# A change to a kernel

A Trainium2 kernel in raw Bass. Each change is traced through the code before it is run; then its result is given, and at the end why.

## The inputs

From the reference program:

~~~python
kernel_name = 'mk_adaln_d1_jaxref_r4_26d60f'
~~~

The reference program's inputs, by name, type and shape:

~~~text
L0_attn_X: float32 [2, 1024, 512]
L0_attn_W_in: float32 [512, 1536]
L0_attn_b_in: float32 [1536]
L0_attn_W_out: float32 [512, 512]
L0_attn_b_out: float32 [512]
L0_attn_gamma: float32 [512]
L0_attn_beta: float32 [512]
L0_ffn_gate_w: float32 [512, 8]
L0_ffn_w_gate: float32 [8, 512, 352]
L0_ffn_w_up: float32 [8, 512, 352]
L0_ffn_w_down: float32 [8, 352, 512]
L0_ffn_sw_gate: float32 [512, 704]
L0_ffn_sw_up: float32 [512, 704]
L0_ffn_sw_down: float32 [704, 512]
L0_c: float32 [2, 512]
L0_wmod: float32 [512, 3072]
~~~

## The kernel

This version passes the check below. Parts that the changes do not touch are left out, as marked.

~~~python
import numpy as np
import concourse.bass as bass
from concourse import mybir
from contextlib import ExitStack
F32, F32R, I32 = mybir.dt.float32, mybir.dt.float32r, mybir.dt.int32
ALU, ACT, AX = mybir.AluOpType, mybir.ActivationFunctionType, mybir.AxisListType
P = 128
B, S, D = 2, 1024, 512
T = B * S
NT = T // P
GT = 4
GN = GT * P
NG = T // GN
DC = D // P
ROT = D // 2
EPS = 1e-5
E, H, HS = 8, 352, 704
SM = [min(P, HS - P * m) for m in range(-(-HS // P))]
RM = [min(P, H - P * m) for m in range(-(-H // P))]
NS, NR = len(SM), len(RM)
# ... lines 21 to 23 left out
COLS = ROUNDS * E * CT
TCOLS = COLS + CT
# ... lines 26 to 36 stand in the diff
    def dram(name, shape, dt=F32):
        return nc.dram_tensor(name, shape, dt, kind="Internal").ap()
    mod_d = dram("mod_d", [B, 6 * D])
    base_d = dram("base_d", [T, D])
# ... lines 41 to 44 left out
    with ctx:
        ctx.enter_context(nc.allow_non_contiguous_dma(reason="vectors of a few hundred values"))
        def sem(name):
            return ctx.enter_context(nc.semaphore(name))
        def region(stack):
            return lambda name, shape, dt=F32: stack.enter_context(nc.sbuf_tensor(name, shape, dt))
        sb = region(ctx)
        with ExitStack() as r_phase:
            al = region(r_phase)
# ... lines 54 to 59 stand in the diff
            wkv = al("wkv", [P, 2, 2, DC, D], F32R)
            cos = al("cos", [P, S])
            sin = al("sin", [P, S])
            sq = al("sq", [P, 2, GN])
# ... lines 64 to 67 left out
        bc_c = sb("bc_c", [P, B, D])
        bc_ga = sb("bc_ga", [P, B, D])
        bc_gb = sb("bc_gb", [P, B, D])
        bout, mabs = bc_gb[:, 0, :], bc_gb[0:B, 1, :]
        ident = sb("ident", [P, P])
# ... lines 73 to 76 left out
        scT = sb("scT", [P, DC, B])
        gb_col = sb("gb_col", [P, 2, DC])
        b_col = sb("b_col", [P, 3, DC])
# ... lines 80 to 82 left out
        mv = sb("mv", [P, GT, 2])
        ve = sb("ve", [P, GT])
        rs = sb("rs", [P, GT])
# ... lines 86 to 88 left out
        gw = sb("gw", [P, DC, E])
# ... lines 90 to 92 left out
        gi = sb("gi", [P, 2, CT], I32)
        si = sb("si", [P, 2, CT], I32)
        wc = sb("wc", [P, 2, 2, CT])
# ... lines 96 to 102 stand in the diff
                atmp = al1("atmp", [P, 2, GN])
                kv = al1("kv", [P, 5, GN])
                rk = al1("rk", [P, 2, GN])
                rv = al1("rv", [P, 2, GN])
                mrow = al1("mrow", [B, D])
            qa = al("qa", [P, 2, DC, GN], F32R)
            tmp = al("tmp", [P, DC, GN])
            stage = al("stage", [P, 2, 2 * D])
            rows = al("rows", [P, GT, D])
            hx = al("hx", [P, GT, D])
        with ExitStack() as s_phase:
            al = region(s_phase)
# ... lines 115 to 142 left out
            ewst = al("ewst", [P, 2, NR * D])
            tab = al("tab", [P, TCOLS, 2], I32)
# ... lines 145 to 168 stand in the diff
        w_mm, a_done, a_ready = sem("w_mm"), sem("a_done"), sem("a_ready")
        q_mm, qa_hi, qa_lo, y_mm = sem("q_mm"), sem("qa_hi"), sem("qa_lo"), sem("y_mm")
        base_in = [sem(f"base_in{j}") for j in range(GT)]
        x2_ready, h2_half, h2_ready = sem("x2_ready"), sem("h2_half"), sem("h2_ready")
        x2_out = [sem(f"x2_out{j}") for j in range(GT)]
        h2_out = [sem(f"h2_out{j}") for j in range(GT)]
        t2_mm, t2_hi, t2_lo, lg_mm = sem("t2_mm"), sem("t2_hi"), sem("t2_lo"), sem("lg_mm")
# ... lines 176 to 180 left out
        s_gu_mm, s_silu, s_mul, s_hi, s_lo = sem("s_gu_mm"), sem("s_silu"), sem("s_mul"), sem("s_hi"), sem("s_lo")
# ... lines 182 to 186 left out
        idx_ready, picked_in = sem("idx_ready"), sem("picked_in")
        wc_ready, gs_ready, gsel_ready = sem("wc_ready"), sem("gs_ready"), sem("gsel_ready")
        rt_mm, rt_hi, rt_lo = sem("rt_mm"), sem("rt_hi"), sem("rt_lo")
        gu_mm, r_silu, r_mul, r_hi, r_lo = sem("gu_mm"), sem("r_silu"), sem("r_mul"), sem("r_hi"), sem("r_lo")
        down_mm, y_ready, y_out, added = sem("down_mm"), sem("y_ready"), sem("y_out"), sem("added")
# ... lines 192 to 205 stand in the diff
                return [(sd[0:SM[m], part, m, :], src[0:SM[m], (m % 2) * D:(m % 2 + 1) * D]) for m in (2 * h, 2 * h + 1)]
            ks = slice(2 * h, 2 * h + 2)
# ... lines 208 to 210 left out
            dst = wq[:, part, ks, :] if w == "Q" else wkv[:, part, w == "V", ks, :]
            return [(dst[:, :, 0:ROT].rearrange("p k (two f) -> p k two f", two=2),
                     src[:, :, 0:ROT].rearrange("p k (f two) -> p k two f", two=2)),
                    (dst[:, :, ROT:D], src[:, :, ROT:D])]
        block = ctx.enter_context(nc.Block())
# ... lines 216 to 229 stand in the diff
                    sp.dma_start(dst[:, 0:HS], src).then_inc(piece_in[n % 2], 16)
                    return
                if w == "sdown":
                    at = 2 * h * P
                    dst = dst.rearrange("p (k n) -> p k n", k=2)
# ... lines 235 to 241 left out
                dst = dst.rearrange("p (k n) -> p k n", k=2)
                if w == "O" and h == 0:
                    src = W_out[0:ROT, :].rearrange("(p k) n -> p k n", k=2)
                elif w == "O":
                    src = W_out[half, :].rearrange("(k p) n -> p k n", k=2)
# ... lines 247 to 323 stand in the diff
                sp.dma_start(rows[:, j, :], tile_rows(base_d, t)).then_inc(base_in[j], 16)
            for t in range(GT):
# ... lines 326 to 328 left out
            for g in range(NG):
# ... lines 330 to 335 left out
                for j in range(GT):
# ... lines 337 to 339 left out
                    sp.wait_ge(h2_ready, t + 1)
                    sp.dma_start(tile_rows(h2_d, t), hx[:, j, :]).then_inc(h2_out[j], 16)
# ... lines 342 to 347 stand in the diff
                if t >= 2:
                    sp.wait_ge(s_out[t % 2], 16 * (t // 2))
                sp.wait_ge(x2_out[t % GT], 16 * (t // GT + 1))
                sp.dma_start(xrow[:, t % 2, :], tile_rows(x2_d, t)).then_inc(x2_in[t % 2], 16)
# ... lines 352 to 356 left out
            def load_expert(w, par, pieces=range(3)):
                e = w % E if isinstance(w, int) else sp.snap(w % E)
                before = None if isinstance(w, int) else [sp.snap(3 * w + q - 1) for q in range(3)]
                for q in pieces:
                    slot = (par + q) % 2
# ... lines 362 to 365 left out
                    if q < 2:
                        src = (w_gate, w_up)[q][bass.ds(e, 1), :, :].rearrange("e (k p) n -> p (e k) n", p=P)
                        dst = ewst[:, slot, 0:DC * H].rearrange("p (k n) -> p k n", k=DC)
                        sp.dma_start(dst, src).then_inc(ew_in[q], 16)
                    else:
                        full = H // P
                        dst = ewst[:, slot, 0:full * D].rearrange("p (k n) -> p k n", k=full)
# ... lines 373 to 396 left out
        def _(pool):
            steps = [0]
            def link(ins):
                steps[0] += 1
                ins.then_inc(pool_step, 1)
                pool.wait_ge(pool_step, steps[0])
# ... lines 403 to 410 left out
            pool.affine_select(out=upper[:, :], in_=ones[:, :], compare_op=ALU.is_gt, fill=0.0,
                               base=0, pattern=[[1, P]], channel_multiplier=-1).then_inc(consts, 1)
# ... lines 413 to 443 stand in the diff
                link(pool.tensor_tensor(kv[:, 3, :], kv[:, 3, :], cos[:, at], ALU.mult))
                link(pool.tensor_tensor(kv[:, 3, :], kv[:, 2, :], kv[:, 3, :], ALU.add))
                pool.tensor_tensor(kv[:, 2, :], rv[:, 0, :], rv[:, 1, :], ALU.subtract).then_inc(v_turned, 1)
            def token_weights(g):
                pool.wait_ge(nrm_ready, g + 1)
                if g:
# ... lines 450 to 465 stand in the diff
                norm_power(2 * NG + g)
                for j in range(GT):
                    pool.wait_ge(h2_half, GT * g + j + 1)
                    pool.tensor_tensor(hx[:, j, :], hx[:, j, :], bc_s[:, g // 2, :], ALU.add).then_inc(h2_ready, 1)
# ... lines 470 to 517 left out
        def _(act):
            def split_hi(n):
                w, h = PIECES[n]
                arrived(act, n)
                for dst, src in split_views(n, 0):
                    last = nc.scalar.activation(dst, src, ACT.Copy)
                last.then_inc(hi_done, 1)
# ... lines 525 to 535 left out
            def copy_kv(g, n):
                i, m = KV_ORDER[n]
                N = 8 * g + n
                act.wait_ge(kv_mm, N + 1)
                if n < 4 and g:
                    act.wait_ge(a_done, DC * g)
                if n >= 4:
                    act.wait_ge(prod, DC * g + (1, 2, 2, 3)[n - 4])
                bias = b_col[:, i, m:m + 1]
                src = bank[KV_BANKS[n % 4]][:, :]
                nc.scalar.activation(kv[:, KV_SLOT[n], :], src, ACT.Identity, bias=bias).then_inc(kv_copied, 1)
                if N >= 2:
                    act.wait_ge(sq_mm, N - 1)
                nc.scalar.activation(sq[:, n % 2, :], src, ACT.Square, bias=bias).then_inc(sq_ready, 1)
            act.wait_ge(c_in, 16 * B)
# ... lines 551 to 568 stand in the diff
                for m in range(DC):
                    act.wait_ge(q_mm, DC * g + m + 1)
                    if g == 0:
                        act.wait_ge(t_lo, NT)
# ... lines 573 to 580 stand in the diff
                    nc.scalar.activation(qa[:, 0, m, :], src, ACT.Identity, **col).then_inc(qa_hi, 1)
            def transposed2(g):
                for k in range(DC):
                    n = DC * g + k
                    act.wait_ge(t2_mm, n + 1)
                    src = bank[T2_BANKS[k % 2]][:, :]
                    if k == 0:
                        act.wait_ge(qa_lo, DC * (g + 1))
                    nc.scalar.activation(tmp[:, k, :], src, ACT.Copy)
                    nc.scalar.activation(xt[:, g, 0, k, :], src, ACT.Copy).then_inc(t2_hi, 1)
# ... lines 591 to 604 left out
            def shared(g):
                for m in range(NS):
                    s_silu_of(g, m)
                    if m:
                        s_hi_of(g, m - 1)
                    if g == 0 and m >= 3:
                        split_hi(25 + m)
                s_hi_of(g, NS - 1)
# ... lines 613 to 656 left out
            act.wait_ge(a_done, NT)
            act.wait_ge(sq_mm, 8 * NG)
            scaled_q(0)
# ... lines 660 to 670 stand in the diff
            shared(2)
# ... lines 672 to 695 left out
        def _(dve):
            steps = [0]
            def link(ins):
                steps[0] += 1
                ins.then_inc(dve_step, 1)
                dve.wait_ge(dve_step, steps[0])
            def split_lo(n):
                i = SPLITS.index(PIECES[n])
                arrived(dve, n)
                dve.wait_ge(hi_done, i + 1)
                his = split_views(n, 0)
                for (dst, src), (hi, _) in zip(split_views(n, 1), his):
                    last = dve.tensor_tensor(dst, src, hi.bitcast(F32), ALU.subtract)
# ... lines 709 to 715 stand in the diff
                    dve.wait_ge(mod_out, 16 * i)
                if w in ("sa", "sb"):
                    dve.tensor_copy(row, src).then_inc(mod_row, 1)
                elif w in ("ca", "cb"):
                    dve.tensor_scalar_add(row, src, 1.0).then_inc(mod_row, 1)
                else:
                    link(dve.tensor_copy(row, src))
                    link(dve.scalar_tensor_tensor(mabs, row, -1.0, row, ALU.mult, ALU.max))
                    dve.tensor_scalar(row, row, 0.0, 2.0, ALU.is_ge, ALU.mult)
# ... lines 725 to 731 stand in the diff
                for j in range(GT):
# ... lines 733 to 751 stand in the diff
                for j in range(GT):
                    last = dve.tensor_tensor(hx[:, j, :], hx[:, j, :], bc_c[:, b, :], ALU.mult)
                link(last)
# ... lines 755 to 765 stand in the diff
                    dve.tensor_tensor(xt[:, g, 1, k, :], atmp[:, k % 2, :], xt[:, g, 0, k, :].bitcast(F32),
                                      ALU.subtract).then_inc(t_lo, 1)
# ... lines 768 to 783 left out
            def sum_products(g):
                dve.wait_ge(w_mm, g + 1)
                dve.wait_ge(prod, DC * (g + 1))
                for m in range(DC):
                    weighted = kv[:, (0, 1, 2, 4)[m], :]
                    dve.tensor_tensor_reduce(out=weighted, in0=weighted,
                                             in1=bank[W_BANK][:, :], scale=1.0, scalar=0.0, op0=ALU.mult,
                                             op1=ALU.add, accum_out=a_part[:, g, m:m + 1]).then_inc(a_done, 1)
            def finish_a(b):
                n = NG // B
                dve.wait_ge(a_done, DC * n * (b + 1))
# ... lines 795 to 810 stand in the diff
                    finish_a(0)
# ... lines 812 to 815 left out
                    second_norm(g + 1)
# ... lines 817 to 859 stand in the diff
                dve.wait_ge(s_silu, n + 1)
                dve.tensor_tensor(gbuf[n % 3][0:r, :], gbuf[n % 3][0:r, :], bank[UP_BANKS[m % 2]][0:r, :], ALU.mult)\
                    .then_inc(s_mul, 1)
# ... lines 863 to 868 left out
            def shared(g):
                for m in range(NS):
                    s_mul_of(g, m)
                    if m:
                        s_lo_of(g, m - 1)
                    if g == 0 and m >= 3:
                        split_lo(25 + m)
                s_lo_of(g, NS - 1)
# ... lines 877 to 953 left out
            def expert_lo(w, par, q):
# ... lines 955 to 961 left out
                for r, a, z, at in parts:
                    last = dve.tensor_tensor(ew[par][0:r, 1, a:z], ewst[0:r, slot, at:at + z - a],
# ... lines 964 to 999 left out
            dve.wait_ge(bc_in, 16 * 5)
# ... lines 1001 to 1015 stand in the diff
            top_two()
            shared(1)
# ... lines 1018 to 1050 left out
        def _(pe):
            def product3(dst, a, b, first, last):
                nc.tensor.matmul(dst, a[0], b[0], start=first, stop=False)
                nc.tensor.matmul(dst, a[0], b[1], start=False, stop=False)
                return nc.tensor.matmul(dst, a[1], b[0], start=False, stop=last)
            def mod_matmul(i):
                w = MODS[i]
# ... lines 1058 to 1069 stand in the diff
                pe.wait_ge(xn_ready, GT * (g + 1))
                for k in range(DC):
                    n = DC * g + k
                    if n >= 2:
# ... lines 1074 to 1089 stand in the diff
                last.then_inc(kv_mm, 1)
            def square_sums(g, n):
# ... lines 1092 to 1097 left out
                                            ones[:, 0:1], start=n == 0 and j == 0, stop=n == 7 and j == GT - 1,
                                            skip_group_check=True)
# ... lines 1100 to 1106 stand in the diff
                    last = nc.tensor.matmul(bank[W_BANK][:, j * P:(j + 1) * P], wtok[:, j:j + 1].to_broadcast([P, P]),
                                            ident[:, :], start=True, stop=True)
                last.then_inc(w_mm, 1)
            def q_matmul(g, chunks=range(DC)):
                for m in chunks:
                    n = DC * g + m
                    if n >= 3:
                        pe.wait_ge(qa_hi, n - 2)
                    for k in range(DC):
                        last = product3(bank[Q_BANKS[n % 3]][:, :], [wq[:, s, k, m * P:(m + 1) * P] for s in range(2)],
                                        [xt[:, g, s, k, :] for s in range(2)], k == 0, k == DC - 1)
# ... lines 1118 to 1126 stand in the diff
                    kv_matmul(g, n)
                    if n == 0 and g:
# ... lines 1129 to 1148 stand in the diff
                    if n >= 2:
                        pe.wait_ge(s_mul, n - 1)
                    for i, to in enumerate((GATE_BANKS, UP_BANKS)):
                        for k in range(DC):
                            last = product3(bank[to[m % 2]][0:r, :], [sgu[:, s, i, k, m * P:m * P + r] for s in range(2)],
                                            [xt[:, g, s, k, :] for s in range(2)], k == 0, k == DC - 1)
                    last.then_inc(s_gu_mm, 1)
# ... lines 1156 to 1181 left out
            def expert_gate_up(u, par):
                for c in range(2 * NR):
# ... lines 1184 to 1189 left out
                    for i, to in enumerate((GATE_BANKS, UP_BANKS)):
                        for k in range(DC):
                            col = (i * DC + k) * H + m * P
# ... lines 1193 to 1195 left out
            def expert_down(u, par):
                pe.wait_ge(ew_lo, 3 * u + 3)
                for j in range(CT):
# ... lines 1199 to 1203 left out
                    for m in range(NR):
                        r, col = RM[m], 2 * DC * H + m * D
                        last = product3(bank[DOWN_BANKS[(par + j) % 2]][:, :],
# ... lines 1207 to 1228 stand in the diff
                    if n >= 2:
                        pe.wait_ge(t2_hi, n - 1)
                    for j in range(GT):
# ... lines 1232 to 1237 stand in the diff
                    for k in range(DC):
# ... lines 1239 to 1246 stand in the diff
                    if g == NG - 1:
                        pe.wait_ge(t2_lo, NT)
# ... lines 1249 to 1291 left out
~~~

## The check

Each version is built for the chip and then run in the instruction-level simulator with its race detector on. The run must end, and the outputs must be finite and agree with the reference within bounds. A version can fail by a data race, a semaphore race, a deadlock, NaN or inf, wrong values, a read of memory that it has not written, or a refusal by the build. The simulator fills memory that was never written with NaN and refuses most reads of bytes that still belong to an earlier tile.

## Change 1, to the kernel above

~~~diff
--- before.py
+++ after.py
@@ -26,11 +26,12 @@
 HALF = CAP // 2
 EW = 2 * DC * H + NR * D
 MOD = ["sa", "ca", "ga", "sb", "cb", "gb"]
-WEIGHTS = ["sa", "ca", "K", "V", "ga", "sb", "cb", "Q", "O", "gb"]
+WEIGHTS = ["sa", "ca", "K", "V", "ga", "sb", "cb", "gb", "Q", "O"]
 PIECES = [(w, h) for w in WEIGHTS for h in range(2)]
 PIECES += [(w, k) for k in range(DC) for w in ("sgate", "sup")]
 PIECES += [("sdown", k) for k in range(NS // 2)]
 MODS = [w for w in WEIGHTS if w in MOD]
+EARLY = 8
 SPLITS = [p for p in PIECES if p[0] not in MOD]
 def build(nc, X, W_in, b_in, W_out, b_out, gamma, beta, gate_w, w_gate, w_up, w_down,
           sw_gate, sw_up, sw_down, c, wmod, cos_t, sin_t, out):
@@ -54,6 +55,10 @@
             ew0 = al("ew0", [P, 2, EW], F32R)
             ht0 = al("ht0", [P, 2, DC, CAP], F32R)
             picked = al("picked", [P, CT, D])
+        with ExitStack() as start:
+            al = region(start)
+            al("xt_head", [P, NG // 2, 2 * DC * GN])
+            early = al("early", [P, EARLY, 2 * D])
         xt = sb("xt", [P, NG, 2, DC, GN], F32R)
         with ExitStack() as a1_phase:
             al = region(a1_phase)
@@ -96,7 +101,13 @@
         begin = sb("begin", [P, 5])
         with ExitStack() as a_phase:
             al = region(a_phase)
+            with ExitStack() as a1_phase:
+                rows1 = region(a1_phase)("rows1", [P, GT, D])
             wq = al("wq", [P, 2, DC, D], F32R)
+            with ExitStack() as a1_phase:
+                al1 = region(a1_phase)
+                xn = al1("xn", [P, GT, D])
+                hb = al1("hb", [P, 2, D])
             wo = al("wo", [P, 2, DC, D], F32R)
             with ExitStack() as a1_phase:
                 al1 = region(a1_phase)
@@ -145,24 +156,26 @@
             w01 = al("w01", [P, 2, TCOLS])
             gidx = al("gidx", [P, TCOLS], I32)
         gbuf = [a[:, 0, :] for a in (bc_s, bc_c, bc_ga)]
-        modrow = [mrow[:, :]] * 5 + [sq[0:B, 0, :]]
+        a1_rows = (rows, rows1)
+        ygate = bc_gb
         bank = [ctx.enter_context(nc.psum_tensor(f"bank{i}", [P, GN], F32)) for i in range(8)]
         T_BANKS, KV_BANKS, NORM_BANK, W_BANK = (0, 1), (2, 3, 4, 5), 6, 7
         GATE_BANKS, UP_BANKS, DOWN_BANKS, RT_BANKS = (2, 4), (3, 5), (6, 7), (0, 1)
         Q_BANKS, Y_BANKS, T2_BANKS, LG_BANK = (2, 3, 4), (6, 7), (0, 5), 1
         consts = sem("consts")
-        small_in = sem("small_in")
+        small_in, bias_in, table_in = sem("small_in"), sem("bias_in"), sem("table_in")
         c_in = sem("c_in")
         sc_ready = sem("sc_ready")
+        early_in = [sem(f"early_in{i}") for i in range(EARLY)]
         piece_in = [sem(f"piece_in{i}") for i in range(2)]
         mod_mm, mod_row, mod_out, bc_in = sem("mod_mm"), sem("mod_row"), sem("mod_out"), sem("bc_in")
         bout_in = sem("bout_in")
         hi_done, lo_done = sem("hi_done"), sem("lo_done")
-        x_in = [sem(f"x_in{j}") for j in range(GT)]
+        x_in = [sem(f"x_in{j}") for j in range(2 * GT)]
         dve_step, pool_step, act_step = sem("dve_step"), sem("pool_step"), sem("act_step")
         ve_ready, rs_ready = sem("ve_ready"), sem("rs_ready")
         h_ready, h_read, base_ready = sem("h_ready"), sem("h_read"), sem("base_ready")
-        base_out = [sem(f"base_out{j}") for j in range(GT)]
+        base_out = [sem(f"base_out{j}") for j in range(2 * GT)]
         xn_ready, t_mm, t_hi, t_lo = sem("xn_ready"), sem("t_mm"), sem("t_hi"), sem("t_lo")
         kv_mm, kv_copied, sq_ready, sq_mm = sem("kv_mm"), sem("kv_copied"), sem("sq_ready"), sem("sq_mm")
         v_turned, prod, nrm_ready, w_ready = sem("v_turned"), sem("prod"), sem("nrm_ready"), sem("w_ready")
@@ -192,14 +205,19 @@
         ew, ht = (ew0, ew1), (ht0, ht1)
         EW_PART = [(0, DC * H), (DC * H, 2 * DC * H), (2 * DC * H, EW)]
         def arrived(eng, n):
-            eng.wait_ge(piece_in[n % 2], 16 * (n // 2 + 1 + (n == len(PIECES) - 1)))
+            if n < EARLY:
+                return eng.wait_ge(early_in[n], 16)
+            n -= EARLY
+            eng.wait_ge(piece_in[n % 2], 16 * (n // 2 + 1 + (n == len(PIECES) - EARLY - 1)))
+        def piece_slot(n):
+            return early[:, n, :] if n < EARLY else stage[:, n % 2, :]
         def tile_rows(ap, t):
             return ap[t * P:(t + 1) * P, :]
         KV_ORDER = [(0, 0), (0, 1), (1, 0), (1, 1), (0, 2), (1, 2), (0, 3), (1, 3)]
         KV_SLOT = [0, 1, 2, 3, 2, 3, 4, 3]
         def split_views(n, part):
             w, h = PIECES[n]
-            src = stage[:, n % 2, :]
+            src = piece_slot(n)
             if w in ("sgate", "sup"):
                 return [(sgu[:, part, w == "sup", h, :], src[:, 0:HS])]
             if w == "sdown":
@@ -216,14 +234,15 @@
         @block.sync
         def _(sp):
             def load_piece(n):
-                if n >= 2:
+                if n >= EARLY + 2:
                     w, h = PIECES[n - 2]
                     if w in MOD:
                         sp.wait_ge(mod_mm, 2 * MODS.index(w) + h + 1)
                     else:
                         sp.wait_ge(lo_done, SPLITS.index(PIECES[n - 2]) + 1)
                 w, h = PIECES[n]
-                dst = stage[:, n % 2, :]
+                dst = piece_slot(n)
+                arrives = early_in[n] if n < EARLY else piece_in[n % 2]
                 half = slice(2 * h * P, 2 * (h + 1) * P)
                 if w in ("sgate", "sup"):
                     src = (sw_gate if w == "sgate" else sw_up)[h * P:(h + 1) * P, :]
@@ -247,77 +266,85 @@
                 else:
                     col = D * ("Q", "K", "V").index(w) if w in "QKV" else D * MOD.index(w)
                     src = (W_in if w in "QKV" else wmod)[half, col:col + D].rearrange("(k p) n -> p k n", k=2)
-                sp.dma_start(dst, src).then_inc(piece_in[n % 2], 16)
+                sp.dma_start(dst, src).then_inc(arrives, 16)
             def load_x(t):
-                if t >= GT:
-                    sp.wait_ge(base_out[t % GT], 16 * (t // GT))
-                sp.dma_start(rows[:, t % GT, :], tile_rows(X, t)).then_inc(x_in[t % GT], 16)
+                slot, g = t % (2 * GT), t // GT
+                if g >= 2:
+                    sp.wait_ge(base_out[slot], 16 * (g // 2))
+                sp.dma_start(a1_rows[g % 2][:, t % GT, :], tile_rows(X, t)).then_inc(x_in[slot], 16)
             def store_base(t):
+                slot, g = t % (2 * GT), t // GT
                 sp.wait_ge(base_ready, t + 1)
-                sp.dma_start(tile_rows(base_d, t), rows[:, t % GT, :]).then_inc(base_out[t % GT], 16)
+                sp.dma_start(tile_rows(base_d, t), a1_rows[g % 2][:, t % GT, :]).then_inc(base_out[slot], 16)
             def store_mod(i):
                 col = D * MOD.index(MODS[i])
                 sp.wait_ge(mod_row, i + 1)
-                sp.dma_start(mod_d[:, col:col + D], modrow[i]).then_inc(mod_out, 16)
+                sp.dma_start(mod_d[:, col:col + D], mrow[:, :]).then_inc(mod_out, 16)
             def spread_mod(i):
                 w = MODS[i]
                 col = D * MOD.index(w)
                 sp.wait_ge(mod_out, 16 * (i + 1))
                 dst = {"sa": bc_s, "ca": bc_c, "ga": bc_ga, "sb": bc_s, "cb": bc_c, "gb": bc_gb}[w]
-                if w in ("sb", "cb", "gb"):
+                if w in ("sb", "cb"):
                     sp.wait_ge(h_ready, NT)
+                if w == "gb":
                     sp.wait_ge(h_read, NT)
+                    sp.wait_ge(x2_ready, NT)
                 sp.dma_start(dst[:, :, :], mod_d[:, col:col + D].partition_broadcast(P)).then_inc(bc_in, 16)
             for b in range(B):
                 sp.dma_start(cT[:, :, b], c[b, :].rearrange("(k p) -> p k", p=P)).then_inc(c_in, 16)
-            for n in range(2):
+            for n in range(4):
                 load_piece(n)
             for t in range(GT):
                 load_x(t)
-            for n in range(2, 4):
+            for n in range(4, EARLY):
                 load_piece(n)
             sp.dma_start(gb_col[:, 0, :], gamma.rearrange("(k p) -> p k", p=P)).then_inc(small_in, 16)
             sp.dma_start(gb_col[:, 1, :], beta.rearrange("(k p) -> p k", p=P)).then_inc(small_in, 16)
-            for i, part in enumerate((1, 2, 0)):
-                seg = b_in[part * D:(part + 1) * D]
-                sp.dma_start(b_col[:, i, 0:2], seg[0:ROT].rearrange("(p k) -> p k", k=2)).then_inc(small_in, 16)
-                sp.dma_start(b_col[:, i, 2:4], seg[ROT:D].rearrange("(k p) -> p k", p=P)).then_inc(small_in, 16)
-            sp.dma_start(gw[:, :, :], gate_w.rearrange("(k p) e -> p k e", p=P)).then_inc(small_in, 16)
-            sp.dma_start(cos[:, :], cos_t).then_inc(small_in, 16)
-            sp.dma_start(sin[:, :], sin_t).then_inc(small_in, 16)
-            sp.dma_start(bout, b_out.partition_broadcast(P)).then_inc(bout_in, 16)
             for i in range(2):
                 store_mod(i)
                 spread_mod(i)
-            for n in range(4, 10):
-                load_piece(n)
+            load_piece(8)
+            load_piece(9)
+            sp.dma_start(bout, b_out.partition_broadcast(P)).then_inc(bout_in, 16)
+            for i, part in enumerate((1, 2, 0)):
+                seg = b_in[part * D:(part + 1) * D]
+                sp.dma_start(b_col[:, i, 0:2], seg[0:ROT].rearrange("(p k) -> p k", k=2)).then_inc(bias_in, 16)
+                sp.dma_start(b_col[:, i, 2:4], seg[ROT:D].rearrange("(k p) -> p k", p=P)).then_inc(bias_in, 16)
+            for t in range(GT, 2 * GT):
+                load_x(t)
+            sp.dma_start(cos[:, :], cos_t).then_inc(table_in, 16)
+            sp.dma_start(sin[:, :], sin_t).then_inc(table_in, 16)
+            sp.dma_start(gw[:, :, :], gate_w.rearrange("(k p) e -> p k e", p=P)).then_inc(table_in, 16)
             store_mod(2)
             spread_mod(2)
             load_piece(10)
             load_piece(11)
-            for t in range(2 * GT):
+            for t in range(GT):
                 store_base(t)
-                load_x(GT + t)
+                load_x(2 * GT + t)
             store_mod(3)
             load_piece(12)
             load_piece(13)
-            for t in range(2 * GT, 3 * GT):
+            for t in range(GT, 2 * GT):
                 store_base(t)
-                load_x(GT + t)
+                load_x(2 * GT + t)
             store_mod(4)
-            for n in range(14, 18):
-                load_piece(n)
-            for t in range(3 * GT, NT):
+            load_piece(14)
+            load_piece(15)
+            for t in range(2 * GT, NT):
                 store_base(t)
+            store_mod(5)
+            load_piece(16)
+            load_piece(17)
             spread_mod(3)
             spread_mod(4)
             load_piece(18)
             load_piece(19)
-            store_mod(5)
-            spread_mod(5)
             def load_base(t):
                 j = t % GT
-                sp.wait_ge(base_out[j], 16 * NG)
+                for slot in (j, GT + j):
+                    sp.wait_ge(base_out[slot], 16 * NG // 2)
                 if t >= GT:
                     sp.wait_ge(x2_out[j], 16 * (t // GT))
                     sp.wait_ge(h2_half, t - GT + 1)
@@ -342,6 +369,7 @@
                 if g == 0:
                     sp.dma_start(out[T:T + CAP, :], X[0:CAP, :]).then_inc(pad_in, 16)
             load_piece(30)
+            spread_mod(5)
             sp.wait_ge(tab_ready, 1)
             sp.dma_start(slot_d.rearrange("(p c) two -> p c two", p=P), tab[:, 0:COLS, :]).then_inc(slot0_out, 16)
             def load_x2(t):
@@ -413,31 +441,30 @@
             def norm_power(n):
                 pool.wait_ge(ve_ready, n + 1)
                 pool.tensor_tensor(rs[:, :], ve[:, :], nhalf[:, 0:GT], ALU.pow).then_inc(rs_ready, 1)
-            def base_rows(g):
-                b = g // (NG // B)
-                def add_bias(j):
-                    pool.wait_ge(h_ready, GT * g + j + 1)
-                    pool.tensor_tensor(rv[:, j % 2, :], hx[:, j, :], bout, ALU.add).then_inc(h_read, 1)
-                def finish(j):
-                    pool.wait_ge(h_read, GT * g + j + 1)
-                    link(pool.tensor_tensor(rv[:, j % 2, :], rv[:, j % 2, :], bc_ga[:, b, :], ALU.mult))
-                    pool.tensor_tensor(rows[:, j, :], rows[:, j, :], rv[:, j % 2, :], ALU.add)\
-                        .then_inc(base_ready, 1)
-                add_bias(0)
-                add_bias(1)
+            def add_bias(g, j):
+                pool.wait_ge(h_ready, GT * g + j + 1)
+                if GT * g + j >= 2:
+                    pool.wait_ge(base_ready, GT * g + j - 1)
+                pool.tensor_tensor(hb[:, j % 2, :], hx[:, j, :], bout, ALU.add).then_inc(h_read, 1)
+            def finish_base(g, j):
+                row = a1_rows[g % 2][:, j, :]
+                pool.wait_ge(h_read, GT * g + j + 1)
+                link(pool.tensor_tensor(hb[:, j % 2, :], hb[:, j % 2, :], bc_ga[:, g // (NG // B), :], ALU.mult))
+                pool.tensor_tensor(row, row, hb[:, j % 2, :], ALU.add).then_inc(base_ready, 1)
+            def base_start(g):
+                add_bias(g, 0)
+                add_bias(g, 1)
                 norm_power(2 * g + 1)
-                finish(0)
-                pool.wait_ge(base_ready, GT * g + 1)
-                add_bias(2)
-                finish(1)
-                pool.wait_ge(base_ready, GT * g + 2)
-                add_bias(3)
-                finish(2)
-                finish(3)
+            def base_rest(g):
+                finish_base(g, 0)
+                add_bias(g, 2)
+                finish_base(g, 1)
+                add_bias(g, 3)
+                finish_base(g, 2)
+                finish_base(g, 3)
             def turn_v(g):
                 at = slice((g * GN) % S, (g * GN) % S + GN)
                 pool.wait_ge(kv_copied, 8 * g + 4)
-                pool.wait_ge(base_ready, min(GT * (g + 2), NT))
                 pool.tensor_tensor(rv[:, 0, :], kv[:, 2, :], cos[:, at], ALU.mult)
                 link(pool.tensor_tensor(rv[:, 1, :], kv[:, 3, :], sin[:, at], ALU.mult))
                 pool.tensor_tensor(kv[:, 2, :], kv[:, 2, :], sin[:, at], ALU.mult)
@@ -450,16 +477,19 @@
                     pool.wait_ge(w_mm, g)
                 link(pool.tensor_tensor(rnm[:, :, :], nrm[:, :, :], nhalf[:, :].rearrange("p (t k) -> p t k", k=2), ALU.pow))
                 pool.tensor_tensor(wtok[:, :], rnm[:, :, 0], rnm[:, :, 1], ALU.mult).then_inc(w_ready, 1)
+            norm_power(0)
             pool.wait_ge(bout_in, 16)
-            pool.wait_ge(small_in, 16 * 11)
-            norm_power(0)
+            base_start(0)
             pool.wait_ge(bc_in, 16 * 3)
-            base_rows(0)
+            base_rest(0)
+            pool.wait_ge(table_in, 16 * 3)
             for g in range(NG):
                 if g + 1 < NG:
                     norm_power(2 * g + 2)
-                    base_rows(g + 1)
+                    base_start(g + 1)
                 turn_v(g)
+                if g + 1 < NG:
+                    base_rest(g + 1)
                 token_weights(g)
             pool.wait_ge(bc_in, 16 * 5)
             for g in range(NG):
@@ -551,18 +581,23 @@
             nc.scalar.activation(scT[:, :, :], cT[:, :, :], ACT.Silu).then_inc(sc_ready, 1)
             for n in range(4, 8):
                 split_hi(n)
-            act.wait_ge(small_in, 16 * 11)
+            act.wait_ge(small_in, 16 * 2)
             transposed(0)
+            act.wait_ge(bias_in, 16 * 6)
             for g in range(NG):
-                for n in range(6):
+                for n in range(7):
                     copy_kv(g, n)
                 if g + 1 < NG:
                     transposed(g + 1)
-                copy_kv(g, 6)
+                else:
+                    for j in range(GT):
+                        act.wait_ge(base_out[GT + j], 16 * NG // 2)
+                    split_hi(16)
+                    split_hi(17)
                 copy_kv(g, 7)
-                if g == 1:
-                    for n in range(14, 18):
-                        split_hi(n)
+            act.wait_ge(base_ready, NT)
+            split_hi(18)
+            split_hi(19)
             def scaled_q(g):
                 b = g // 2
                 act.wait_ge(a_ready, b + 1)
@@ -573,8 +608,9 @@
                         act.wait_ge(a_done, NT)
                     else:
                         act.wait_ge(y_mm, GT * g)
-                        act.wait_ge(lg_mm, g)
-                        act.wait_ge(t2_lo, DC * g)
+                    if g >= 2:
+                        act.wait_ge(lg_mm, g - 1)
+                        act.wait_ge(t2_lo, DC * (g - 1))
                     src = bank[Q_BANKS[(DC * g + m) % 3]][:, :]
                     col = dict(bias=a_col[:, b, 1, m:m + 1], scale=a_col[:, b, 0, m:m + 1])
                     nc.scalar.activation(tmp[:, m, :], src, ACT.Identity, **col)
@@ -660,11 +696,12 @@
             for g in range(NG):
                 for n in range(20 + 2 * g, 22 + 2 * g):
                     split_hi(n)
-                if g == NG - 1:
-                    shared(0)
-                transposed2(g)
+                if g:
+                    transposed2(g - 1)
                 if g + 1 < NG:
                     scaled_q(g + 1)
+            shared(0)
+            transposed2(NG - 1)
             act.wait_ge(lg_ready, 1)
             nc.scalar.activation(sc[:, :, :], sc[:, :, :], ACT.Exp).then_inc(exp_ready, 1)
             shared(1)
@@ -709,7 +746,7 @@
                 last.then_inc(lo_done, 1)
             def mod_vector(i):
                 w = MODS[i]
-                row = modrow[i]
+                row = mrow[:, :]
                 src = bank[W_BANK][0:B, :]
                 dve.wait_ge(mod_mm, 2 * i + 2)
                 if i:
@@ -725,7 +762,7 @@
                     link(dve.tensor_scalar_max(mabs, mabs, 0.25))
                     dve.scalar_tensor_tensor(row, row, -1.0, mabs, ALU.add, ALU.mult)\
                         .then_inc(mod_row, 1)
-            def variance(n, src):
+            def statistics(src):
                 for j in range(GT):
                     last = dve.bn_stats(st6[:, j, :], src[:, j, :])
                 link(last)
@@ -733,19 +770,20 @@
                     last = dve.bn_aggr(mv[:, j, :], st6[:, j, :])
                 link(last)
                 dve.tensor_scalar_add(ve[:, :], mv[:, :, 1], EPS).then_inc(ve_ready, 1)
-                dve.wait_ge(rs_ready, n + 1)
-            def norm_rows(j, src):
-                return dve.tensor_scalar(hx[:, j, :], src[:, j, :], mv[:, j, 0:1], rs[:, j:j + 1],
+            def norm_rows(j, dst, src):
+                return dve.tensor_scalar(dst[:, j, :], src[:, j, :], mv[:, j, 0:1], rs[:, j:j + 1],
                                          ALU.subtract, ALU.mult)
+            def x_statistics(g):
+                for j in range(GT):
+                    dve.wait_ge(x_in[g % 2 * GT + j], 16 * (g // 2 + 1))
+                statistics(a1_rows[g % 2])
             def first_norm(g):
                 b = g // (NG // B)
-                for j in range(GT):
-                    dve.wait_ge(x_in[j], 16 * (g + 1))
-                variance(2 * g, rows)
+                dve.wait_ge(rs_ready, 2 * g + 1)
                 if g:
-                    dve.wait_ge(t_mm, DC * g)
-                for j in range(GT):
-                    last = norm_rows(j, rows)
+                    dve.wait_ge(h_read, GT * g)
+                for j in range(GT):
+                    last = norm_rows(j, hx, a1_rows[g % 2])
                 link(last)
                 if g == 0:
                     dve.wait_ge(bc_in, 16 * 2)
@@ -755,11 +793,13 @@
                 for j in range(GT):
                     dve.tensor_tensor(hx[:, j, :], hx[:, j, :], bc_s[:, b, :], ALU.add).then_inc(h_ready, 1)
                 dve.wait_ge(h_ready, GT * (g + 1))
-                variance(2 * g + 1, hx)
+                statistics(hx)
             def second_norm(g):
-                for j in range(GT):
-                    dve.wait_ge(h_read, GT * g + j + 1)
-                    norm_rows(j, hx).then_inc(xn_ready, 1)
+                dve.wait_ge(rs_ready, 2 * g + 2)
+                if g:
+                    dve.wait_ge(t_mm, DC * g)
+                for j in range(GT):
+                    norm_rows(j, xn, hx).then_inc(xn_ready, 1)
             def transposed_lo(g):
                 for k in range(DC):
                     dve.wait_ge(t_hi, DC * g + k + 1)
@@ -795,16 +835,19 @@
                 link(dve.tensor_tensor(a_col[:, b, 0, :], a_part[:, n * b, :], a_part[:, n * b + 1, :], ALU.add))
                 link(dve.tensor_scalar(a_col[:, b, 0, :], a_col[:, b, 0, :], 0.5, 0.5, ALU.mult, ALU.add))
                 dve.tensor_tensor(a_col[:, b, 1, :], a_col[:, b, 0, :], b_col[:, 2, :], ALU.mult).then_inc(a_ready, 1)
+            x_statistics(0)
             mod_vector(0)
             mod_vector(1)
             for n in range(4, 8):
                 split_lo(n)
-            mod_vector(2)
-            dve.wait_ge(small_in, 16 * 11)
             first_norm(0)
             second_norm(0)
             transposed_lo(0)
+            mod_vector(2)
+            dve.wait_ge(table_in, 16 * 3)
             for g in range(NG):
+                if g + 1 < NG:
+                    x_statistics(g + 1)
                 if g:
                     sum_products(g - 1)
                 if g == 2:
@@ -817,43 +860,53 @@
                 product(g, 2)
                 if g + 1 < NG:
                     transposed_lo(g + 1)
+                else:
+                    split_lo(16)
+                    split_lo(17)
                 product(g, 3)
                 dve.wait_ge(sq_mm, 8 * (g + 1))
                 if g:
                     dve.wait_ge(w_ready, g)
                 dve.tensor_copy(nrm[:, :, :], bank[NORM_BANK][:, 0:2 * GT].rearrange("p (t k) -> p t k", k=2))\
                     .then_inc(nrm_ready, 1)
-                if g < 2:
+                if g < 3:
                     mod_vector(3 + g)
-                if g == 1:
-                    for n in range(14, 18):
-                        split_lo(n)
             sum_products(NG - 1)
             finish_a(1)
-            mod_vector(5)
+            split_lo(18)
+            split_lo(19)
             def qa_lo_parts(g):
                 for m in range(DC):
                     dve.wait_ge(qa_hi, DC * g + m + 1)
                     dve.tensor_tensor(qa[:, 1, m, :], tmp[:, m, :], qa[:, 0, m, :].bitcast(F32), ALU.subtract)\
                         .then_inc(qa_lo, 1)
-            def residual_norm(g):
-                b = g // (NG // B)
+            def residual(g):
                 for j in range(GT):
                     t = GT * g + j
                     dve.wait_ge(y_mm, t + 1)
-                    if g:
-                        dve.wait_ge(t2_mm, DC * g)
+                    link(dve.tensor_tensor(ygate[:, j % 2, :], bank[Y_BANKS[t % 2]][:, :], bc_ga[:, g // (NG // B), :],
+                                           ALU.mult))
+                    dve.wait_ge(base_in[j], 16 * (g + 1))
+                    dve.tensor_tensor(rows[:, j, :], rows[:, j, :], ygate[:, j % 2, :], ALU.add).then_inc(x2_ready, 1)
+                dve.wait_ge(x2_ready, GT * (g + 1))
+                statistics(rows)
+            def ffn_norm(g):
+                dve.wait_ge(rs_ready, 2 * NG + g + 1)
+                if g:
+                    dve.wait_ge(t2_mm, DC * g)
+                    for j in range(GT):
                         dve.wait_ge(h2_out[j], 16 * g)
-                    link(dve.tensor_tensor(hx[:, j, :], bank[Y_BANKS[t % 2]][:, :], bc_ga[:, b, :], ALU.mult))
-                    dve.wait_ge(base_in[j], 16 * (g + 1))
-                    dve.tensor_tensor(rows[:, j, :], rows[:, j, :], hx[:, j, :], ALU.add).then_inc(x2_ready, 1)
-                dve.wait_ge(x2_ready, GT * (g + 1))
-                variance(2 * NG + g, rows)
-                for j in range(GT):
-                    last = norm_rows(j, rows)
+                for j in range(GT):
+                    last = norm_rows(j, hx, rows)
                 link(last)
                 for j in range(GT):
-                    dve.tensor_tensor(hx[:, j, :], hx[:, j, :], bc_c[:, b, :], ALU.mult).then_inc(h2_half, 1)
+                    dve.tensor_tensor(hx[:, j, :], hx[:, j, :], bc_c[:, g // (NG // B), :], ALU.mult)\
+                        .then_inc(h2_half, 1)
+            def transposed2_lo(g):
+                for k in range(DC):
+                    dve.wait_ge(t2_hi, DC * g + k + 1)
+                    dve.tensor_tensor(xt[:, g, 1, k, :], tmp[:, k, :], xt[:, g, 0, k, :].bitcast(F32),
+                                      ALU.subtract).then_inc(t2_lo, 1)
             def s_mul_of(g, m):
                 n = NS * g + m
                 r = SM[m]
@@ -1001,15 +1054,14 @@
             for g in range(NG):
                 for n in range(20 + 2 * g, 22 + 2 * g):
                     split_lo(n)
-                residual_norm(g)
-                if g == NG - 1:
-                    shared(0)
-                for k in range(DC):
-                    dve.wait_ge(t2_hi, DC * g + k + 1)
-                    dve.tensor_tensor(xt[:, g, 1, k, :], tmp[:, k, :], xt[:, g, 0, k, :].bitcast(F32),
-                                      ALU.subtract).then_inc(t2_lo, 1)
+                residual(g)
+                if g:
+                    transposed2_lo(g - 1)
+                ffn_norm(g)
                 if g + 1 < NG:
                     qa_lo_parts(g + 1)
+            shared(0)
+            transposed2_lo(NG - 1)
             gate_scores()
             dve.wait_ge(bc_in, 16 * 6)
             shared_rows(0)
@@ -1058,12 +1110,12 @@
                 if i:
                     pe.wait_ge(mod_row, i)
                 if i > 3:
-                    pe.wait_ge(a_done, DC if i == 4 else NT)
+                    pe.wait_ge(a_done, DC * (i - 3))
                 for h in range(2):
                     n = PIECES.index((w, h))
                     arrived(pe, n)
                     for k in range(2):
-                        last = nc.tensor.matmul(bank[W_BANK][0:B, :], scT[:, 2 * h + k, :], stage[:, n % 2, k * D:(k + 1) * D],
+                        last = nc.tensor.matmul(bank[W_BANK][0:B, :], scT[:, 2 * h + k, :], piece_slot(n)[:, k * D:(k + 1) * D],
                                                 start=h + k == 0, stop=h + k == 2)
                     last.then_inc(mod_mm, 1)
             def transposes(g):
@@ -1074,16 +1126,16 @@
                         pe.wait_ge(t_hi, n - 1)
                     for j in range(GT):
                         last = nc.tensor.transpose(bank[T_BANKS[k % 2]][:, j * P:(j + 1) * P],
-                                                   hx[:, j, k * P:(k + 1) * P], ident[:, :])
+                                                   xn[:, j, k * P:(k + 1) * P], ident[:, :])
                     last.then_inc(t_mm, 1)
             def kv_matmul(g, n):
                 i, m = KV_ORDER[n]
                 N = 8 * g + n
-                if n == 0:
-                    pe.wait_ge(t_lo, DC * (g + 1))
                 if N >= 4:
                     pe.wait_ge(sq_ready, N - 3)
                 for k in range(DC):
+                    if n == 0:
+                        pe.wait_ge(t_lo, DC * g + k + 1)
                     last = product3(bank[KV_BANKS[n % 4]][:, :],
                                     [wkv[:, s, i, k, m * P:(m + 1) * P] for s in range(2)],
                                     [xt[:, g, s, k, :] for s in range(2)], k == 0, k == DC - 1)
@@ -1100,7 +1152,7 @@
                 last.then_inc(sq_mm, 1)
             def spread_weights(g):
                 pe.wait_ge(w_ready, g + 1)
-                pe.wait_ge(mod_row, min(4 + g, 5))
+                pe.wait_ge(mod_row, min(4 + g, 6))
                 if g:
                     pe.wait_ge(a_done, DC * g)
                 for j in range(GT):
@@ -1118,9 +1170,10 @@
                     last.then_inc(q_mm, 1)
             pe.wait_ge(consts, 4)
             pe.wait_ge(sc_ready, 1)
-            for i in range(3):
-                mod_matmul(i)
+            mod_matmul(0)
+            mod_matmul(1)
             transposes(0)
+            mod_matmul(2)
             pe.wait_ge(lo_done, 4)
             for g in range(NG):
                 for n in range(8):
@@ -1129,20 +1182,18 @@
                         spread_weights(g - 1)
                     if n:
                         square_sums(g, n - 1)
-                    if n == 5 and g + 1 < NG:
+                    if n == 7 and g + 1 < NG:
                         transposes(g + 1)
-                if g == 0:
-                    mod_matmul(3)
-                if g == 1:
-                    mod_matmul(4)
+                if g < 3:
+                    mod_matmul(3 + g)
                 if g == NG - 1:
-                    pe.wait_ge(lo_done, 8)
+                    pe.wait_ge(lo_done, 6)
                     pe.wait_ge(sq_ready, 8 * NG)
                     q_matmul(0, range(3))
                 square_sums(g, 7)
             spread_weights(NG - 1)
             q_matmul(0, range(3, DC))
-            mod_matmul(5)
+            pe.wait_ge(lo_done, 8)
             def shared_gate_up(g):
                 for m in range(NS):
                     n, r = NS * g + m, SM[m]
@@ -1207,22 +1258,21 @@
                                         [gtR[0:r, s, m, j * P:(j + 1) * P] for s in range(2)],
                                         [ew[par][0:r, s, col:col + D] for s in range(2)], m == 0, m == NR - 1)
                     last.then_inc(down_mm, 1)
-            for g in range(NG):
-                pe.wait_ge(qa_lo, DC * (g + 1))
-                for j in range(GT):
-                    t = GT * g + j
-                    if t >= 2:
-                        pe.wait_ge(x2_ready, t - 1)
-                    for m in range(DC):
-                        last = product3(bank[Y_BANKS[t % 2]][:, :], [qa[:, s, m, j * P:(j + 1) * P] for s in range(2)],
-                                        [wo[:, s, m, :] for s in range(2)], m == 0, m == DC - 1)
-                    last.then_inc(y_mm, 1)
-                if g + 1 < NG:
-                    q_matmul(g + 1, range(3))
-                else:
-                    pe.wait_ge(lo_done, SPLITS.index(("sup", DC - 1)) + 1)
-                    shared_gate_up(0)
-                    pe.wait_ge(s_mul, NS)
+            def y_matmul(g):
+                for pair in range(GT // 2):
+                    for chunks in (range(DC - 1), range(DC - 1, DC)):
+                        for j in (2 * pair, 2 * pair + 1):
+                            t = GT * g + j
+                            if chunks[0] == 0 and t >= 2:
+                                pe.wait_ge(x2_ready, t - 1)
+                            for m in chunks:
+                                if j == 0 or m == DC - 1:
+                                    pe.wait_ge(qa_lo, DC * g + m + 1)
+                                last = product3(bank[Y_BANKS[t % 2]][:, :], [qa[:, s, m, j * P:(j + 1) * P] for s in range(2)],
+                                                [wo[:, s, m, :] for s in range(2)], m == 0, m == DC - 1)
+                            if chunks[0]:
+                                last.then_inc(y_mm, 1)
+            def transposes2(g):
                 pe.wait_ge(h2_ready, GT * (g + 1))
                 for k in range(DC):
                     n = DC * g + k
@@ -1232,6 +1282,7 @@
                         last = nc.tensor.transpose(bank[T2_BANKS[k % 2]][:, j * P:(j + 1) * P],
                                                    hx[:, j, k * P:(k + 1) * P], ident[:, :])
                     last.then_inc(t2_mm, 1)
+            def gate_logits(g):
                 pe.wait_ge(t2_hi, DC * (g + 1))
                 for j in range(GT):
                     t = GT * g + j
@@ -1239,8 +1290,18 @@
                         last = nc.tensor.matmul(bank[LG_BANK][:, t * E:(t + 1) * E], tmp[:, k, j * P:(j + 1) * P],
                                                 gw[:, k, :], start=k == 0, stop=k == DC - 1)
                 last.then_inc(lg_mm, 1)
+            for g in range(NG):
+                y_matmul(g)
+                if g:
+                    transposes2(g - 1)
+                    gate_logits(g - 1)
                 if g + 1 < NG:
-                    q_matmul(g + 1, range(3, DC))
+                    q_matmul(g + 1)
+            pe.wait_ge(lo_done, SPLITS.index(("sup", DC - 1)) + 1)
+            shared_gate_up(0)
+            pe.wait_ge(s_mul, NS)
+            transposes2(NG - 1)
+            gate_logits(NG - 1)
             pe.wait_ge(lo_done, len(SPLITS))
             for g in range(NG):
                 if g:
~~~

### Trace

1. The diff, in order.
- `WEIGHTS` reordered (gb before Q, O); `EARLY = 8`.
- `early` [P,8,1024] is placed under `xt`, behind a 32768-byte `xt_head`.
- `rows1` is placed under `wq`; `xn` and `hb` under `wo`.
- `mrow` serves all six mod vectors; `ygate = bc_gb`.
- New semaphores `early_in`, `bias_in`, `table_in`; eight `x_in` and eight `base_out`.
- `arrived`, `piece_slot`, `load_piece` and the whole sync order change.
- Pool: `base_start`/`base_rest`. ScalarE: Q and O splits move. VectorE: `statistics` is split from the norms, `residual` from `ffn_norm`.
- PE: mod matmuls move, `y_matmul` runs in pairs, transposes2 and logits lag one group.

2. Space. `rows1` takes 8192 of `wq`'s 16384 bytes. `xn` + `hb` take 8192 + 4096 of `wo`'s 16384. `xt_head` + `early` is 32768 + 32768, equal to `xt`. Nothing grows; about 18 more semaphores come in.

3. Early pieces. Slots 0-3 lie on xt[2], slots 4-7 on xt[3]. Could `transposed(2)` overwrite a piece still being read? It waits for t_mm, and `transposes(2)` follows `mod_matmul(0)` and `(1)` on PE. xn_ready comes from VectorE after `split_lo(4..7)`, which waited `hi_done` for ScalarE's hi splits. Closed.

4. Piece counts. Pieces are K 4-7 with V, ga 8-9, sb 10-11, cb 12-13, gb 14-15, Q 16-17, O 18-19, shared 20-30. `arrived(8)` gives n=0, wait 16. `arrived(30)` gives n=22, equal to 31-8-1, wait 16·13, the last piece counting twice. `load_piece(10)` waits mod_mm 5 (ga half 0), `load_piece(16)` mod_mm 11 (gb half 0), `load_piece(18)` lo_done 5 (Q half 0). The counts agree.

5. `rows1` against wq part 0. `split_hi(16)` first waits `base_out[GT+j]` at 32, the second store of each slot, g=1 and g=3. The `wq` part 1 bytes are not under `rows1`. `xn` is wo part 0: ScalarE has already waited the last t_mm in `transposed(3)`. `hb` lies in wo part 1: `split_lo(18)` waits hi_done, which follows `act.wait_ge(base_ready, NT)`. Closed.

6. Phase A for deadlock.
- `norm_power(0)` precedes `bout_in`, so `first_norm(0)` gets rs_ready 1; `base_start(0)` supplies 2 without ga.
- `mod_vector(2)` follows `transposed_lo(0)`; `base_rest(0)` then gets bc_in 48.
- Trip g: pool `base_start(g+1)` needs only h_ready and base_ready from `base_rest(g)`, before `turn_v(g)`.
- `first_norm(g+1)` needs h_read 4(g+1), from `base_rest(g)` one trip earlier.
- Sync: `store_mod(3)` needs the end of trip 0, and x rows 8-11 are already issued; rows 12-15 follow before trip 2.
- Trip 3: ScalarE copies n=0..6, then splits 16 and 17; VectorE does the lo parts after product 2; PE waits lo_done 6 after kv 7, then sq_ready 32 from `copy_kv(3,7)`, whose sq_mm 30 is met.
Lines 812-815 are left out; the printed waits form no cycle.

7. W_BANK. `mod_matmul(4)` waits a_done 4, `mod_matmul(5)` waits 8, reached by `sum_products(1)` at the start of trip 2. `spread_weights` for 1 and 2 wait mod_row 5 and 6. Closed.

8. `mrow` against `tmp`. atmp, kv, rk, rv end at 22528 and mrow at 24576; qa + tmp also total 24576. So mrow lies on `tmp[:, 3, :]`. Does anything order `store_mod(5)`'s read before `scaled_q(0)` with m=3? `spread_mod(5)` waits mod_out 96 far too late. However, ScalarE first runs `split_hi(16..19)`, and those pieces are issued on the same sync queue after `store_mod(5)`. The Trainium skill's DMA page says that on one queue of one SDMA engine a completed later descriptor guarantees the earlier one has finished reading, though not writing. The store spans two partitions, so k = 2; a 128-partition load uses all 16 engines. The full piece count therefore covers the store's reads. The passing code shows the same shape with `store_mod(4)` and pieces 14-17. Whether the race detector credits this rests on that rule; it is the thinnest ordering here.

9. Small inputs. gb_col waits small_in 32, b_col bias_in 96 on ScalarE. VectorE reads b_col in `finish_a` behind products of copied kv. cos, sin, gw sit behind table_in 48 on pool and VectorE; PE's gw read is downstream of both.

10. bc_gb. `bout` is read by pool until h_read NT. `ygate` is written after y_mm, behind O's splits and base_ready NT. `spread_mod(5)` waits h_read NT and x2_ready NT, past all ygate reads. mabs is VectorE's own use, the last at the end of trip 2.

11. `tmp` in phase B. `transposed2(0)` still waits only qa_lo 4, while tmp now holds `scaled_q(1)`, needing 8. Is this a race? It also waits t2_mm 1, and `transposes2(0)` follows `y_matmul(1)`, which waits qa_lo 5..8. Closed by that chain, likewise for 1 and 2; the last waits 16 directly. `scaled_q(2)` waits lg_mm 1 and t2_lo 4, so the logits and lo reads are finished.

12. `y_matmul`. Banks 6 and 7 hold one open group each, start at m=0 and stop at m=3, so no zero region is shared. t=2 and t=3 wait x2_ready 1 and 2; both earlier y_mm have been issued by then. No cycle: `q_matmul(1)` follows `y_matmul(0)`, so `scaled_q(1)`'s y_mm 4 is met.

13. `hx` and the late banks. `ffn_norm(g)` waits t2_mm 4g and h2_out; PE reaches `transposes2(g-1)` once the first two tiles of `residual(g)` have run. `shared_gate_up(0)` uses banks 2-5 after qa_lo 16 and t2_hi 12; `transposes2(3)` takes bank 5 after s_mul NS. gbuf touches batch 0 rows only, while the remaining `ffn_norm` reads batch 1.

14. Forecast. No deadlock, miscount or unwritten read was found. The riskiest access is `mrow` under `tmp[:, 3, :]`, closed by the arrival waits in `split_hi(16)` to `split_hi(19)`; if the detector wanted mod_out 96 the failure would be a data race. A pass is the likelier result.

Verdict before the run: it passes the check (chance of passing: 66 in 100).

### Result

The version passed the check.

## Why change 1 passed

A near version deadlocked:

~~~text
DeadlockException: Deadlock detected!
simulate(): machine quiescent with 45 timeline(s) still parked — deadlock:
  core 0 I-1335: parked on SemWait { wait: SyncWait { sync_type: semaphore, id: 184, ant_name: Some("lg_mm"), wait_mode: sem_ge_imm, wait_value: Some(1), wait_reg: None }, receive_overhead_ns: 4 }
  core 0 I-2313: parked on SemWait { wait: SyncWait { sync_type: semaphore, id: 163, ant_name: Some("qa_hi"), wait_mode: sem_ge_imm, wait_value: Some(5), wait_reg: None }, receive_overhead_ns: 7 }
[cut]
~~~

From that version to this one:

~~~diff
--- before.py
+++ after.py
@@ -609,6 +609,7 @@
                     else:
                         act.wait_ge(y_mm, GT * g)
-                        act.wait_ge(lg_mm, g)
-                        act.wait_ge(t2_lo, DC * g)
+                    if g >= 2:
+                        act.wait_ge(lg_mm, g - 1)
+                        act.wait_ge(t2_lo, DC * (g - 1))
                     src = bank[Q_BANKS[(DC * g + m) % 3]][:, :]
                     col = dict(bias=a_col[:, b, 1, m:m + 1], scale=a_col[:, b, 0, m:m + 1])
~~~

It passes. The tightest point is the moved order in phase B. The reworked PE loop issues `transposes2(g - 1)` and `gate_logits(g - 1)` after `y_matmul(g)`, and ScalarE issues `transposed2(g - 1)` after `scaled_q(g)`. So `scaled_q(1)` must not wait for group 0's logits. The line `if g >= 2:` keeps that right: beside `a_ready` and `q_mm`, `scaled_q(1)` waits only `y_mm` 4, and `scaled_q(2)` waits `lg_mm` 1 and `t2_lo` 4, both reachable.

The near version kept `act.wait_ge(lg_mm, g)`. There `lg_mm` 1 needs `gate_logits(0)`, which needs `t2_hi` 4 from `transposed2(0)`, behind the parked `scaled_q(1)` on ScalarE. PE stops before that: `q_matmul(1)` at m = 3 waits `qa_hi` 5, and `y_matmul(1)` behind it needs `qa_lo` 5, which needs `qa_hi` 5 too. I-1335, parked on `lg_mm` 1, is likely the `scaled_q(1)` wait; I-2313, on `qa_hi` 5, is either the one in `qa_lo_parts(1)` on VectorE or the one in `q_matmul(1)` on PE; the message does not say which.

Dropping the wait leaves `tmp` safe: `y_mm` 4 implies `qa_lo` 4, and `transposed2(0)` cannot overwrite group 1's `tmp` before `t2_mm` 1, issued after `y_matmul(1)` has waited `qa_lo` 8. The rule, that an in-order queue must not wait on work behind itself, comes from the code's order and the message.

The trace in hindsight. The forecast was right. Steps 11 and 12 decided it: they take `scaled_q(1)` to `y_mm` 4, `scaled_q(2)` to `lg_mm` 1 and `t2_lo` 4, and close `tmp` through `y_matmul(1)`. They do not say that a wait of `scaled_q(1)` on `lg_mm` would close a cycle, so the line that mattered is covered only in part. Step 6 says that `base_start(g+1)` needs only `h_ready` and `base_ready`, but its `norm_power` also waits `ve_ready`, which VectorE supplies right after `h_ready`. Step 8's doubt, `mrow` under `tmp[:, 3, :]`, is settled for the simulator by the pass; on a chip it is not run. Step 6 left the omitted lines beside `finish_a(0)` open.

To carry over. When a consumer stage is moved one group later on two queues, recompute the group index of every wait that protected a shared buffer, and check by hand the first group that the wait still names.
